# Expert phase of the mixture-of-experts layer: a deeper ring of split weights, and the first two experts' weights loaded and split by other engines

A Trainium2 kernel in raw Bass, reviewed for correctness before it was run.

## The reference

~~~python
import numpy as np
import jax
import jax.numpy as jnp
def _softmax(x, axis=-1):
    return jax.nn.softmax(x, axis=axis)
def _gelu(x):
    return jax.nn.gelu(x, approximate=True)
def _silu(x):
    return jax.nn.silu(x)
def _sigmoid(x):
    return jax.nn.sigmoid(x)
def _layernorm(x, axis=-1, eps=1e-05):
    m = jnp.mean(x, axis=axis, keepdims=True)
    v = jnp.var(x, axis=axis, keepdims=True)
    return (x - m) / jnp.sqrt(v + eps)
def _scatter_add(tgt, idx, src, axis=0):
    return tgt.at[idx].add(src)
def _segment_sum(src, seg, n):
    return jax.ops.segment_sum(src, seg, n)
kernel_name = 'mk_xattn_ffn_d1_seqx_r4_f1724b'
def setup_inputs(seed: int=0):
    np.random.seed(seed)
    _w = jnp.asarray
    def _rec_inputs():
        import jax
        import jax.numpy as jnp
        _rk = jax.random.key(seed)
        x = 0.0003765 + 1 * jax.random.normal(jax.random.fold_in(_rk, 1), (16, 256, 512), jnp.float32)
        _lenS = 256 - jax.random.randint(jax.random.fold_in(_rk, 7), (16,), 0, max(1, 256 // 4) + 1, jnp.int32)
        _lenS2 = 256 - jax.random.randint(jax.random.fold_in(_rk, 8), (16,), 0, max(1, 256 // 4) + 1, jnp.int32)
        _ctx_2048P = jax.random.normal(jax.random.fold_in(_rk, 11), (16, 16, 512), jnp.float32)
        _ctx_2048c = jax.random.dirichlet(jax.random.fold_in(_rk, 511), 0.3 * jnp.ones((16,), jnp.float32), (16, 256))
        _ctx_2048t = jnp.einsum('bsk,bkd->bsd', _ctx_2048c, _ctx_2048P)
        _ctx_2048t = _ctx_2048t * jax.lax.rsqrt(jnp.mean(jnp.square(_ctx_2048t)) + 1e-12) * 0.953939
        ctx_2048 = -0.000292821 + 1.00034 * (_ctx_2048t + 0.3 * jax.random.normal(jax.random.fold_in(_rk, 611), (16, 256, 512), jnp.float32))
        return (x, ctx_2048)
    x, ctx_2048 = _rec_inputs()
    def _L0_xattn_setup():
        import jax, jax.numpy as jnp
        import numpy as np
        key = jax.random.key(seed)
        k1, k2, k3, k4, k5 = jax.random.split(key, 5)
        B, D_MODEL, L = (2, 256, 512)
        HEAD_DIM = 8
        H = D_MODEL // HEAD_DIM
        return {'k': jax.random.normal(k1, (B, D_MODEL, L), dtype=jnp.float32), 'v': jax.random.normal(k2, (B, D_MODEL, L), dtype=jnp.float32), 'q': jax.random.normal(k3, (B, D_MODEL, L), dtype=jnp.float32), 'ssm_kernel': jax.random.normal(k4, (H, L), dtype=jnp.float32), 'D': jax.random.normal(k5, (H,), dtype=jnp.float32), 'head_dim': HEAD_DIM}
    _L0_xattn_all = _L0_xattn_setup()
    _L0_xattn_in = {k: v for k, v in _L0_xattn_all.items() if k in ('ssm_kernel', 'D')}
    del _L0_xattn_all
    def _L0_ffn_setup():
        import jax, jax.numpy as jnp
        import numpy as np
        DIM = 512
        EXPERT_DIM = 256
        N_EXPERTS = 16
        TOPK = 2
        N_SHARED = 1
        B, T = (4, 512)
        key = jax.random.key(seed)
        ks = jax.random.split(key, 9)
        s = 0.02
        return {'x': jax.random.normal(ks[0], (B, T, DIM), jnp.float32), 'router_w': jax.random.normal(ks[1], (N_EXPERTS, DIM), jnp.float32) * s, 'router_bias': jnp.zeros((N_EXPERTS,), jnp.float32), 'Wu': jax.random.normal(ks[2], (N_EXPERTS, DIM, EXPERT_DIM), jnp.float32) * s, 'Wg': jax.random.normal(ks[3], (N_EXPERTS, DIM, EXPERT_DIM), jnp.float32) * s, 'Wd': jax.random.normal(ks[4], (N_EXPERTS, EXPERT_DIM, DIM), jnp.float32) * s, 'Su': jax.random.normal(ks[5], (N_SHARED, DIM, EXPERT_DIM * TOPK), jnp.float32) * s, 'Sg': jax.random.normal(ks[6], (N_SHARED, DIM, EXPERT_DIM * TOPK), jnp.float32) * s, 'Sd': jax.random.normal(ks[7], (N_SHARED, EXPERT_DIM * TOPK, DIM), jnp.float32) * s}
    _L0_ffn_all = _L0_ffn_setup()
    _L0_ffn_in = {k: v for k, v in _L0_ffn_all.items() if k in ('router_w', 'router_bias', 'Wu', 'Wg', 'Wd', 'Su', 'Sg', 'Sd')}
    del _L0_ffn_all
    return {'x': x, 'ctx_2048': ctx_2048, 'L0_xattn_ssm_kernel': _L0_xattn_in['ssm_kernel'], 'L0_xattn_D': _L0_xattn_in['D'], 'L0_ffn_router_w': _L0_ffn_in['router_w'], 'L0_ffn_router_bias': _L0_ffn_in['router_bias'], 'L0_ffn_Wu': _L0_ffn_in['Wu'], 'L0_ffn_Wg': _L0_ffn_in['Wg'], 'L0_ffn_Wd': _L0_ffn_in['Wd'], 'L0_ffn_Su': _L0_ffn_in['Su'], 'L0_ffn_Sg': _L0_ffn_in['Sg'], 'L0_ffn_Sd': _L0_ffn_in['Sd']}
def reference(x, ctx_2048, L0_xattn_ssm_kernel, L0_xattn_D, L0_ffn_router_w, L0_ffn_router_bias, L0_ffn_Wu, L0_ffn_Wg, L0_ffn_Wd, L0_ffn_Su, L0_ffn_Sg, L0_ffn_Sd):
    import jax
    import jax.numpy as jnp
    def _L0_xattn_ref(k, v, q, ssm_kernel, D, head_dim):
        import jax, jax.numpy as jnp
        import numpy as np
        B, HD, L = k.shape
        H = HD // head_dim
        fft_size = 2 * L
        k_ = k.reshape(B, H, head_dim, L)
        v_ = v.reshape(B, H, head_dim, L)
        q_ = q.reshape(B, H, head_dim, L)
        kv = jnp.einsum('bhil,bhjl->bijhl', k_, v_)
        kv_f = jnp.fft.rfft(kv, n=fft_size)
        kernel_f = jnp.fft.rfft(ssm_kernel, n=fft_size)
        y = jnp.fft.irfft(kv_f * kernel_f, n=fft_size)[..., :L]
        out = y + kv * D[None, None, None, :, None]
        out = jnp.einsum('bijhl,bhil->bjhl', out, q_)
        out = jnp.transpose(out, (0, 2, 1, 3)).reshape(B, H * head_dim, L)
        return out.astype(k.dtype)
    def _L0_ffn_ref(x, router_w, router_bias, Wu, Wg, Wd, Su, Sg, Sd):
        import jax, jax.numpy as jnp
        import numpy as np
        DIM = 512
        EXPERT_DIM = 256
        N_EXPERTS = 16
        TOPK = 2
        N_SHARED = 1
        B, T = (4, 512)
        Bx, Tx, D = x.shape
        flat = x.reshape(Bx * Tx, D)
        logits = flat @ router_w.T
        scores = jax.nn.softmax(logits, axis=-1)
        _, topk_idx = jax.lax.top_k(logits + router_bias, TOPK)
        topk_scores = jnp.take_along_axis(scores, topk_idx, axis=-1)
        topk_scores = topk_scores / topk_scores.sum(-1, keepdims=True)
        combine = jnp.einsum('nk,nke->ne', topk_scores, jax.nn.one_hot(topk_idx, N_EXPERTS, dtype=scores.dtype))
        out = jnp.zeros_like(flat)
        for e in range(N_EXPERTS):
            h = jax.nn.silu(flat @ Wu[e]) * (flat @ Wg[e])
            out = out + combine[:, e:e + 1] * (h @ Wd[e])
        for s in range(N_SHARED):
            out = out + jax.nn.silu(flat @ Su[s]) * (flat @ Sg[s]) @ Sd[s]
        return out.reshape(Bx, Tx, D)
    x = x + _L0_xattn_ref(ctx_2048, ctx_2048, _layernorm(x, axis=-1), L0_xattn_ssm_kernel, L0_xattn_D, 8)
    x = x + _L0_ffn_ref(_layernorm(x, axis=-1), L0_ffn_router_w, L0_ffn_router_bias, L0_ffn_Wu, L0_ffn_Wg, L0_ffn_Wd, L0_ffn_Su, L0_ffn_Sg, L0_ffn_Sd)
    return x
_drawn_inputs = setup_inputs
def setup_inputs(seed=0):
    import zlib
    import numpy as np
    out = dict(_drawn_inputs(seed))
    spreads = {'L0_ffn_router_bias': (0.0, 0.8)}
    factors = {'L0_ffn_router_w': 8.0,
     'L0_ffn_Wu': 8.0,
     'L0_ffn_Wg': 8.0,
     'L0_ffn_Wd': 8.0,
     'L0_ffn_Su': 8.0,
     'L0_ffn_Sg': 8.0,
     'L0_ffn_Sd': 8.0}
    for name, (base, spread) in spreads.items():
        noise = np.random.default_rng([zlib.crc32(name.encode()), seed]).standard_normal(out[name].shape)
        drawn = base * np.exp(spread * noise) if base else spread * noise
        out[name] = jnp.asarray(drawn.astype(out[name].dtype))
    for name, factor in factors.items():
        out[name] = (out[name] * factor).astype(out[name].dtype)
    return out
~~~

## The kernel before

This version passed the check below.

Parts that the change does not touch are left out, as marked.

~~~python
from contextlib import ExitStack, contextmanager
import concourse.bass as bass
from concourse import mybir
ALU = mybir.AluOpType
ACT = mybir.ActivationFunctionType
F32 = mybir.dt.float32
F32R = mybir.dt.float32r
U32 = mybir.dt.uint32
I32 = mybir.dt.int32
AX_X = mybir.AxisListType.X
P = 128
EPS = 1e-5
HALVES = 2
def three_passes(nc, out, w_hi, w_lo, x_hi, x_lo, first, last):
    nc.tensor.matmul(out, w_hi, x_hi, start=first, stop=False)
    nc.tensor.matmul(out, w_lo, x_hi, start=False, stop=False)
    return nc.tensor.matmul(out, w_hi, x_lo, start=False, stop=last)
def f32(ap):
    return ap.bitcast(F32)
@contextmanager
def phase_semaphores(nc):
    taken = []
    def take(name):
        taken.append(nc.alloc_semaphore(name=name))
# ... lines 25 to 28 left out
class Shapes:
    def __init__(self, x, taps, router, wu):
        self.B, self.S, self.L = x.shape
        self.H = taps.shape[0]
# ... lines 33 to 48 left out
def prepare(nc, sh, taps, skip, router, taps_rev, router_T, ident, eps):
    H, L, LC, RB, E = sh.H, sh.L, sh.LC, sh.RB, sh.E
    with ExitStack() as ctx:
        take = ctx.enter_context(phase_semaphores(nc))
        raw = ctx.enter_context(nc.sbuf_tensor("taps_raw", [H, L], F32))
        rev = ctx.enter_context(nc.sbuf_tensor("taps_reversed", [H, RB], F32))
        d = ctx.enter_context(nc.sbuf_tensor("skip_weight", [H, 1], F32))
# ... lines 56 to 63 left out
        router_rows = ctx.enter_context(nc.sbuf_tensor("router_rows", [E, L], F32))
        ps = ctx.enter_context(nc.psum_tensor("router_turned", [P, LC, E], F32))
        block = ctx.enter_context(nc.Block())
        @block.sync
        def _(sp):
            sp.dma_start(raw[:, :], taps).then_inc(loaded, 16)
            sp.dma_start(d[:, :], skip.rearrange("(h a) -> h a", a=1)).then_inc(d_loaded, 16)
            sp.dma_start(router_rows[:, :], router).then_inc(router_loaded, 16)
# ... lines 72 to 75 left out
        def _(pool):
            nc.gpsimd.memset(ident[:, :], 0.0).then_inc(blank, 1)
            pool.wait_ge(blank, 1)
            nc.gpsimd.affine_select(out=ident[:, :], in_=ident[:, :], compare_op=ALU.not_equal, fill=1.0,
# ... lines 80 to 88 left out
        def _(dve):
            nc.vector.memset(eps[:, :], EPS)
            nc.vector.memset(rev[:, L:RB], 0.0).then_inc(cleared, 1)
            dve.wait_ge(loaded, 16)
            nc.vector.tensor_copy(rev[:, 0:L], raw[:, ::-1]).then_inc(turned, 1)
            dve.wait_ge(turned, 1)
            dve.wait_ge(cleared, 1)
# ... lines 96 to 99 left out
def change_rows(nc, sh, leaving, entering, x, ctx_rows, cT, qT, oT, x_mid, x_mid_normed, router_T, logits, ident, eps):
    L, LC, HB, H, C, CE, E = sh.L, sh.LC, sh.HB, sh.H, sh.C, sh.CE, sh.E
    U = 4
    NK = sh.S // P
    heads = P // C
    STEPS = sh.HT // U
    here = f"rows{leaving}{entering}"
    with ExitStack() as ctx:
        take = ctx.enter_context(phase_semaphores(nc))
        def sb(name, shape):
            return ctx.enter_context(nc.sbuf_tensor(f"{name}_{here}", shape, F32))
        def ps(name, shape=(P, L)):
            return ctx.enter_context(nc.psum_tensor(f"{name}_{here}", list(shape), F32))
# ... lines 113 to 141 left out
        def place(t, i, u):
            v = t[:, :].rearrange("p (c n) -> p c n", c=LC)
            v = v[:, :, bass.ds(i * (U // NK * H * CE) + (u // NK * H + u % NK * heads) * CE, heads * CE)]
            return v.rearrange("p c (h r) -> p c h r", r=CE)
        def keep(copy, t, src, i, u, done):
            d, s = place(t, i, u), src[:, :].rearrange("p (c h r) -> p c h r", c=LC, r=C)
            copy(d[:, :, :, 0:C], s)
            copy(d[:, :, :, C:CE], s[:, :, :, 0:CE - C]).then_inc(done, 1)
        @block.sync
        def _(sp):
# ... lines 152 to 185 left out
        def _(act):
# ... lines 187 to 190 left out
            def body(a, b):
# ... lines 192 to 206 left out
                if b is not None and leaving is not None:
                    act.wait_ge(logits_done, b + 1)
                    nc.scalar.copy(logits[:, bass.ds(b * (U * E) + leaving * sh.HT * E, U * E)], psL[:, :]).then_inc(logits_kept, 1)
                if a is not None and leaving is not None:
                    act.wait_ge(l_mean_done, a + 1)
# ... lines 212 to 226 left out
        def _(dve):
# ... lines 228 to 233 left out
            def norms(b):
# ... lines 235 to 240 left out
                for u in range(U):
                    n = b * U + u
                    if leaving is not None:
# ... lines 244 to 246 left out
                        nc.vector.tensor_scalar(l_xn[:, u, :], l_mid[:, u, :], l_mv[:, u, 0:1], l_rstd[:, u, :],
                                                ALU.subtract, ALU.mult).then_inc(normed, 1)
                    if entering is not None:
                        dve.wait_ge(rstd_done, b + 1)
                        dve.wait_ge(x_turned, n + 1)
                        nc.vector.tensor_scalar(xn[:, u, :], xin[:, u, :], mv[:, u, 0:1], rstd[:, u, :],
                                                ALU.subtract, ALU.mult).then_inc(x_normed, 1)
            def body(a, b):
                if b is not None:
# ... lines 256 to 287 left out
        def _(pe):
            def turn(out, src, done):
                for c in range(LC):
                    last = nc.tensor.transpose(out[:, c * P:(c + 1) * P], src(c), ident[:, :])
                last.then_inc(done, 1)
            def route(b, u):
                pe.wait_ge(xT_kept, b * U + u + 2)
# ... lines 295 to 333 left out
            body(0, None)
            with pe.Fori(0, STEPS - 1) as i:
                body(i + 1, i)
            body(None, STEPS - 1)
def long_convolution(nc, sh, half, taps_rev, cT, qT, gathered):
    L, LC, HB, H, C, CE, ND, NP = sh.L, sh.LC, sh.HB, sh.H, sh.C, sh.CE, sh.ND, sh.NP
    G = LC * HB
    GS = H * CE
    N = HB * NP
    ZR = gathered.shape[0] // (HALVES * (H // 2) * P)
    with ExitStack() as ctx:
        take = ctx.enter_context(phase_semaphores(nc))
        def sb(name, shape):
            return [ctx.enter_context(nc.sbuf_tensor(f"{name}{k}_conv{half}", shape, F32)) for k in range(2)]
# ... lines 348 to 352 left out
        y = [ctx.enter_context(nc.psum_tensor(f"conv_out{k}_{half}", [P, LC, 512], F32)) for k in range(2)]
        t_loaded = [sem(f"t_loaded{k}") for k in range(2)]
        prod_done = sem("prod_done")
        t_ready, conv_done, terms_done = sem("t_ready"), sem("conv_done"), sem("terms_done")
        folded, summed, holds = sem("folded"), sem("summed"), sem("holds")
        cleared, filled = sem("cleared"), sem("filled")
        ZERO_ROWS = gathered.shape[0] // (HALVES * (H // 2) * ZR)
        slots = gathered.rearrange("(n z) d -> n (z d)", z=ZR)
        zero = ctx.enter_context(nc.sbuf_tensor(f"zeros_conv{half}", [ZERO_ROWS, ZR * L], F32))
        block = ctx.enter_context(nc.Block())
        FULL = (ND - 1) * C
        def head(t, h, pattern, row=0, chunk=0):
            v = t[:, bass.ds(h * CE + (row + chunk * HB * GS), CE - row)]
            return bass.AP(tensor=v.tensor, offset=v.offset, ap=[list(v.ap[0])] + pattern)
        def terms(k):
            return z[k][:, :].rearrange("p (g t j) -> p g t j", t=C, j=C)
        @block.sync
        def _(sp):
            with sp.Fori(0, H // 2) as i:
                for k in range(2):
                    sp.wait_ge(t_ready, i * 2 + k + 1)
                    src = bass.AP(tensor=taps_rev.tensor, offset=taps_rev[bass.ds(i * 2 + k, 1), :].offset, ap=[[1, P], [1, L]])
                    sp.dma_start(traw[k][:, :], src).then_inc(t_loaded[k], 16)
        @block.gpsimd
        def _(pool):
            pool.sem_inc(folded, 2)
            def products(h, k):
                pool.wait_ge(conv_done, h + 1)
                each = kv[k][:, :].rearrange("p (g r) -> p g r", r=NP)
                nc.gpsimd.tensor_tensor(
                    each[:, :, 0:FULL].rearrange("p g (d j) -> p g d j", j=C),
                    head(cT, h, [[GS, G], [0, ND - 1], [1, C]]), head(cT, h, [[GS, G], [1, ND - 1], [1, C]]), ALU.mult)
                nc.gpsimd.tensor_tensor(each[:, :, FULL:NP], head(cT, h, [[GS, G], [1, C // 2]]),
                                        head(cT, h, [[GS, G], [1, C // 2]], C // 2), ALU.mult).then_inc(prod_done, 1)
            def fold(h, k):
                pool.wait_ge(terms_done, h + 3)
                nc.gpsimd.tensor_tensor(terms(k)[:, :, 0:C - ND, :], terms(k)[:, :, 0:C - ND, :],
                                        terms(k)[:, :, ND:C, :], ALU.add).then_inc(folded, 1)
            products(0, 0)
            products(1, 1)
            with pool.Fori(0, H // 2 - 1) as i:
                for k in range(2):
                    products(i * 2 + 2 + k, k)
# ... lines 396 to 399 left out
        def _(act):
            act.sem_inc(t_ready, 2)
            act.wait_ge(cleared, 1)
            with act.Fori(0, H // 2) as i:
                for k in range(2):
                    act.wait_ge(t_loaded[k], i * 16 + 16)
                    act.wait_ge(conv_done, i * 2 + k + 1)
                    nc.scalar.activation(toep[k][:, :], traw[k][:, ::-1], ACT.Copy).then_inc(t_ready, 1)
                act.dma_start(slots[bass.ds(i * ZERO_ROWS + half * (H // 2) * ZERO_ROWS, ZERO_ROWS), :],
                              zero[:, :]).then_inc(filled, 16)
            act.wait_ge(filled, 16 * (H // 2))
        @block.tensor
        def _(pe):
            pe.sem_inc(conv_done, 2)
            with pe.Fori(0, H // 2) as i:
                for k in range(2):
                    n = i * 2 + k + 1
                    pe.wait_ge(t_ready, n + 2)
                    pe.wait_ge(prod_done, n)
                    pe.wait_ge(terms_done, n)
                    for lc in range(LC):
                        for mc in range(lc + 1):
                            last = nc.tensor.matmul(y[k][:, lc, 0:N], toep[k][:, (lc - mc) * P:(lc - mc + 1) * P],
                                                    kv[k][:, mc * N:(mc + 1) * N], start=mc == 0, stop=mc == lc)
                    last.then_inc(conv_done, 1)
        @block.vector
        def _(dve):
            dve.sem_inc(terms_done, 2)
            nc.vector.memset(zero[:, :], 0.0).then_inc(cleared, 1)
            dve.sem_inc(summed, 2)
            def multiply(h, k):
                dve.wait_ge(conv_done, h + 3)
                dve.wait_ge(summed, h + 1)
                zt = z[k][:, :].rearrange("p (c b t j) -> p c b t j", c=LC, b=HB, j=C)
                each = y[k][:, :, 0:N].rearrange("p c (b r) -> p c b r", r=NP)
                for c in range(LC):
                    q = head(qT, h, [[GS, HB], [1, ND - 1], [1, C]], 0, c)
                    nc.vector.tensor_tensor(zt[:, c, :, 0:ND - 1, :], each[:, c, :, 0:FULL].rearrange("p b (d j) -> p b d j", j=C), q, ALU.mult)
                for row, other in ((0, C // 2), (C // 2, 0)):
                    q = head(qT, h, [[HB * GS, LC], [GS, HB], [1, C // 2]], other)
                    nc.vector.tensor_tensor(zt[:, :, :, ND - 1, row:row + C // 2], each[:, :, :, FULL:NP], q, ALU.mult)
                for d in range(1, ND - 1):
                    for lo, hi, off in ((0, C - d, d), (C - d, C, d - C)):
                        q = head(qT, h, [[HB * GS, LC], [GS, HB], [1, hi - lo]], lo)
                        last = nc.vector.tensor_tensor(zt[:, :, :, ND - 1 + d, lo + off:hi + off], each[:, :, :, d * C + lo:d * C + hi], q, ALU.mult)
                last.then_inc(terms_done, 1)
            def add_up(h, k):
                dve.wait_ge(folded, h + 3)
                dve.sem_inc(holds, 1)
                nc.vector.tensor_reduce(head(qT, h, [[GS, G], [1, C]]),
                                        terms(k)[:, :, 0:ND, :].rearrange("p g t j -> p g j t"), AX_X, ALU.add).then_inc(summed, 1)
            multiply(0, 0)
            with dve.Fori(0, H // 2 - 1) as i:
                multiply(i * 2 + 1, 1)
                add_up(i * 2, 0)
                multiply(i * 2 + 2, 0)
                add_up(i * 2 + 1, 1)
            multiply(H - 1, 1)
            add_up(H - 2, 0)
            add_up(H - 1, 1)
def experts(nc, sh, gathered, results, tile_expert, expert_end, wu, wg, wd, ident):
    L, LC, F, NT, E = sh.L, sh.LC, sh.F, sh.NT, sh.E
    FC = F // P
    W = LC * 2 * F + FC * L
    UP = LC * 2 * F
    with ExitStack() as ctx:
        take = ctx.enter_context(phase_semaphores(nc))
        def one(name, shape, dt=F32):
            return ctx.enter_context(nc.sbuf_tensor(f"{name}_expert", shape, dt))
        def pair(name, shape, dt=F32):
            return [one(f"{name}{k}", shape, dt) for k in range(2)]
        def bank2(name):
            return [ctx.enter_context(nc.psum_tensor(f"{name}{k}_expert", [P, L], F32)) for k in range(2)]
        def sem(name):
            return take(f"{name}_expert")
        def sem2(name):
            return [sem(f"{name}{k}") for k in range(2)]
        raw = pair("raw_weights", [P, W])
        w_hi, w_lo = one("weights_hi", [P, 2 * W], F32R), one("weights_lo", [P, 2 * W], F32R)
        rows = [one(f"rows{k}", [P, L]) for k in range(4)]
        xhi, xlo = pair("xT_hi", [P, LC * P], F32R), pair("xT_lo", [P, LC * P], F32R)
        gate, h = pair("gated", [P, F]), pair("hidden", [P, F])
        hhi, hlo = pair("hiddenT_hi", [P, F], F32R), pair("hiddenT_lo", [P, F], F32R)
        out = pair("out_rows", [P, L])
        psT, psU, psH, psY = bank2("turned"), bank2("up"), bank2("hidden_turned"), bank2("down")
        rows_loaded, stored, w_loaded = [sem(f"rows_loaded{k}") for k in range(4)], sem2("stored"), sem2("w_loaded")
        turned, x_hi, x_lo = sem("turned"), sem("x_hi"), sem("x_lo")
        up_done, silu_done, h_done, h_turned, h_hi, h_lo = (sem("up_done"), sem("silu_done"), sem("h_done"),
                                                            sem("h_turned"), sem("h_hi"), sem("h_lo"))
        down_done, copied = sem("down_done"), sem("copied")
        w_hi_done, w_ready, holds = sem("w_hi"), sem("w_ready"), sem("holds")
        block = ctx.enter_context(nc.Block())
        def tiles(eng, first, last, body):
            with eng.Fori(0, (last - first) // 4) as i:
                for k in range(4):
                    body(i * 4 + (first + k), (first + k) % 4)
        def run(eng, body):
            for j in (-2, -1, 0, 1):
                body(j, j % 4)
            tiles(eng, 2, 2 + (NT - 4) // 4 * 4, body)
            for j in range(2 + (NT - 4) // 4 * 4, NT + 1):
                body(j, j % 4)
        def there(j, ahead):
            return not isinstance(j, int) or 0 <= j + ahead < NT
        @block.sync
        def _(sp):
            for k in range(2):
                sp.sem_inc(stored[k], 16)
            def load(j, s):
                sp.wait_ge(turned, j + 1)
                sp.dma_start(rows[s][:, :], gathered[bass.ds(j * P, P), :]).then_inc(rows_loaded[s], 16)
            def body(j, s):
                if there(j, 5):
                    load(j + 5, (s + 5) % 4)
                if there(j, -1):
                    sp.wait_ge(copied, j + 2)
                    sp.dma_start(results[bass.ds((j - 1) * P, P), :], out[(s - 1) % 2][:, :]).then_inc(stored[(s - 1) % 2], 16)
            for j in range(3):
                load(j, j)
            run(sp, body)
            for k in range(2):
                sp.wait_ge(stored[k], 16 * ((NT + 1 - k) // 2 + 1))
        @block.scalar
        def _(act):
            act.sem_inc(copied, 2)
            def body(j, s):
                k = s % 2
                if there(j, 2):
                    act.wait_ge(turned, j + 2 + 5)
                    act.wait_ge(up_done, j + 2 + 1)
                    nc.scalar.activation(xhi[k][:, :], psT[k][:, :], ACT.Copy).then_inc(x_hi, 1)
                if there(j, 1):
                    act.wait_ge(up_done, j + 1 + 3)
                    nc.scalar.activation(gate[1 - k][:, :], psU[1 - k][:, 0:F], ACT.Silu).then_inc(silu_done, 1)
                if there(j, 0):
                    act.wait_ge(h_turned, j + 3)
                    act.wait_ge(down_done, j + 1)
                    nc.scalar.activation(hhi[k][:, :], psH[k][:, 0:F], ACT.Copy).then_inc(h_hi, 1)
                if there(j, -1):
                    act.wait_ge(down_done, j - 1 + 3)
                    act.wait_ge(stored[1 - k], (j - 1 - (1 - k)) * 8 + 16)
                    nc.scalar.copy(out[1 - k][:, :], psY[1 - k][:, :]).then_inc(copied, 1)
            run(act, body)
        @block.vector
        def _(dve):
            dve.sem_inc(x_lo, 2)
            dve.sem_inc(h_done, 2)
            dve.sem_inc(h_lo, 2)
            def body(j, s):
                k = s % 2
                if there(j, 2):
                    dve.wait_ge(x_hi, j + 2 + 1)
                    nc.vector.tensor_tensor(xlo[k][:, :], psT[k][:, :], f32(xhi[k][:, :]), ALU.subtract).then_inc(x_lo, 1)
                if there(j, 1):
                    dve.wait_ge(silu_done, j + 1 + 1)
                    dve.wait_ge(h_turned, j + 1 + 1)
                    nc.vector.tensor_tensor(h[1 - k][:, :], psU[1 - k][:, F:2 * F], gate[1 - k][:, :], ALU.mult).then_inc(h_done, 1)
                if there(j, 0):
                    dve.wait_ge(h_hi, j + 1)
                    nc.vector.tensor_tensor(hlo[k][:, :], psH[k][:, 0:F], f32(hhi[k][:, :]), ALU.subtract).then_inc(h_lo, 1)
            run(dve, body)
        @block.gpsimd
        def _(pool):
            def load(e, s):
                up = raw[s][:, 0:UP].rearrange("p (c n) -> p c n", c=LC)
                for n, w in enumerate((wu, wg)):
                    pool.dma_start(up[:, :, n * F:(n + 1) * F],
                                   w[bass.ds(e, 1)].rearrange("e (p c) n -> (e p) c n", c=LC)).then_inc(w_loaded[s], 16)
                pool.dma_start(raw[s][:, UP:W].rearrange("p (c n) -> p c n", c=FC),
                               wd[bass.ds(e, 1)].rearrange("e (p c) n -> (e p) c n", c=FC)).then_inc(w_loaded[s], 16)
            def split(e, s, wait_tiles):
                if wait_tiles:
                    end = pool.value_load(expert_end[0:1, bass.ds(e - 2, 1)], min_val=0, max_val=NT)
                    pool.wait_ge(down_done, end + 2)
                    pool.sem_inc(holds, 1)
                pool.wait_ge(w_loaded[s], (e - s) * 24 + 48)
                pool.sem_inc(holds, 1)
                to = slice(s * W, (s + 1) * W)
                nc.gpsimd.tensor_copy(w_hi[:, to], raw[s][:, :]).then_inc(w_hi_done, 1)
                pool.wait_ge(w_hi_done, e + 1)
                nc.gpsimd.tensor_tensor(w_lo[:, to], raw[s][:, :], f32(w_hi[:, to]), ALU.subtract).then_inc(w_ready, 1)
            load(0, 0)
            load(1, 1)
            def body(e, s, wait_tiles=True):
                split(e, s, wait_tiles)
                pool.wait_ge(w_ready, e + 1)
                pool.sem_inc(holds, 1)
                load(e + 2, s)
            body(0, 0, False)
            body(1, 1, False)
            with pool.Fori(0, (E - 4) // 2) as i:
                for k in range(2):
                    body(i * 2 + (2 + k), k)
            split(E - 2, 0, True)
            split(E - 1, 1, True)
        @block.tensor
        def _(pe):
            pe.sem_inc(turned, 4)
            pe.sem_inc(up_done, 2)
            pe.sem_inc(h_turned, 2)
            pe.sem_inc(down_done, 2)
            def turn(bank, src, done):
                for c, columns in enumerate(src):
                    last = nc.tensor.transpose(bank[:, c * P:(c + 1) * P], columns, ident[:, :])
                last.then_inc(done, 1)
            def products(bank, hi, lo, chunks, e, start, done):
                at = (e & 1) * W + start
                for c in range(chunks):
                    part = slice(c * P, (c + 1) * P)
                    w = bass.ds(at + c * L, L)
                    nc.tensor.matmul(bank[:, :], hi[:, part], w_hi[:, w], start=c == 0, stop=False)
                    nc.tensor.matmul(bank[:, :], lo[:, part], w_hi[:, w], start=False, stop=False)
                    last = nc.tensor.matmul(bank[:, :], hi[:, part], w_lo[:, w], start=False, stop=c == chunks - 1)
                last.then_inc(done, 1)
            def expert_of(j):
                return pe.value_load(tile_expert[0:1, bass.ds(j, 1)], min_val=0, max_val=E - 1)
            def body(j, s):
                k = s % 2
                if there(j, 2):
                    pe.wait_ge(rows_loaded[(s + 2) % 4], (j + 2 - (s + 2) % 4) * 4 + 16)
                    pe.wait_ge(x_lo, j + 2 + 1)
                    turn(psT[k], [rows[(s + 2) % 4][:, c::LC] for c in range(LC)], turned)
                if there(j, 1):
                    e = expert_of(j + 1)
                    pe.wait_ge(w_ready, e + 1)
                    pe.wait_ge(x_lo, j + 1 + 3)
                    pe.wait_ge(h_done, j + 1 + 1)
                    products(psU[1 - k], xhi[1 - k], xlo[1 - k], LC, e, 0, up_done)
                if there(j, 0):
                    pe.wait_ge(h_done, j + 3)
                    pe.wait_ge(h_lo, j + 1)
                    turn(psH[k], [h[k][:, c::FC] for c in range(FC)], h_turned)
                if there(j, -1):
                    e = expert_of(j - 1)
                    pe.wait_ge(h_lo, j - 1 + 3)
                    pe.wait_ge(copied, j - 1 + 1)
                    products(psY[1 - k], hhi[1 - k], hlo[1 - k], FC, e, UP, down_done)
            run(pe, body)
def routing(nc, sh, sb, sem, logits, bias, slots, weights, tile_expert, expert_end, sums):
    E, TT, NT, R = sh.E, sh.TT, sh.NT, P
    bias_b = sb("bias", [P, E])
    choice = sb("choice", [P, TT, E])
    top = sb("top", [P, TT, 8])
    at = sb("top_at", [P, TT, 8], U32)
    at_f = sb("top_at_f", [P, 2, TT])
    expert_i, expert_id = sb("expert_ids_i", [P, E], I32), sb("expert_ids", [P, E])
    step_i, step_at = sb("tile_steps_i", [P, NT], I32), sb("tile_steps", [P, NT])
    hot = sb("hot", [P, 2, E, TT])
    both = sb("both", [P, E, TT])
    ones, before = sb("ones", [P, P]), sb("before", [P, P])
    ones_row = sb("ones_row", [P, E * TT])
    upto = sb("upto", [P, E, TT])
# ... lines 652 to 654 left out
    KT = sh.T // R
# ... lines 656 to 672 left out
    def constants(pool):
        nc.gpsimd.iota(expert_i[:, :], [[1, E]], base=0, channel_multiplier=0).then_inc(made, 1)
        nc.gpsimd.iota(step_i[:, :], [[1, NT]], base=0, channel_multiplier=0).then_inc(made, 1)
        nc.gpsimd.memset(ones[:, :], 1.0).then_inc(made, 1)
        nc.gpsimd.memset(ones_row[:, :], 1.0).then_inc(made, 1)
        pool.wait_ge(made, 4)
        nc.gpsimd.affine_select(out=before[:, :], in_=ones[:, :], compare_op=ALU.is_gt, fill=0.0,
                                base=0, pattern=[[1, P]], channel_multiplier=-1).then_inc(made, 1)
    def exponentials(act):
        act.wait_ge(shift_done, 1)
        nc.scalar.activation(expd[:, :, :], shifted[:, :, :], ACT.Exp).then_inc(exp_done, 1)
    def count_tokens(pe):
        pe.wait_ge(made, 5)
        pe.wait_ge(both_done, 1)
        flat = both[:, :, :].rearrange("p e t -> p (e t)")
        nc.tensor.matmul(bank[0], before[:, :], flat, start=True, stop=True)
        nc.tensor.matmul(bank[1], ones[:, :], flat, start=True, stop=True).then_inc(counted, 1)
    steps = [0]
    v = nc.vector
# ... lines 692 to 695 left out
    def choose(dve):
# ... lines 697 to 701 left out
        for t in range(TT):
            last = v.max_index(at[:, t, :], top[:, t, :], choice[:, t, :])
        then(last)
        then(v.tensor_copy(at_f[:, :, :], at[:, :, 0:2].rearrange("p t k -> p k t")))
        dve.wait_ge(made, 5)
        v.tensor_copy(step_at[:, :], step_i[:, :])
# ... lines 708 to 717 left out
    def rank_tokens(dve):
        dve.wait_ge(counts_read, 2)
        then(v.tensor_tensor_scan(upto[:, :, :].rearrange("p e t -> p (e t)"), ones_row[:, :],
                                  counts[:, :, :].rearrange("p e t -> p (e t)"), 0.0, ALU.mult, ALU.add))
        then(v.tensor_tensor(rank[:, :, :], upto[:, :, :], counts[:, :, :], ALU.subtract))
        then(v.tensor_tensor(count[:, :], upto[:, :, TT - 1], rank[:, :, 0], ALU.subtract))
        then(v.tensor_scalar(full[:, :, :], step_at[:, 0:KT].unsqueeze(1).to_broadcast([P, E, KT]), float(R), None, ALU.mult))
        then(v.tensor_tensor(full[:, :, :], count[:, :].unsqueeze(2).to_broadcast([P, E, KT]), full[:, :, :], ALU.is_gt))
        then(v.tensor_reduce(tiles[:, :], full[:, :, :], AX_X, ALU.add))
        then(v.tensor_tensor_scan(tiles_upto[:, :], ones_row[:, 0:E], tiles[:, :], 0.0, ALU.mult, ALU.add))
        then(v.tensor_tensor(origin[:, :], tiles_upto[:, :], tiles[:, :], ALU.subtract))
        then(v.tensor_scalar(origin[:, :], origin[:, :], float(R), None, ALU.mult))
        then(v.tensor_tensor(origin[:, :], origin[:, :], rank[:, :, 0], ALU.subtract))
        then(v.tensor_tensor(rank[:, :, :], rank[:, :, :], before_part[:, :, :], ALU.add))
        then(v.tensor_tensor(rank[:, :, :], rank[:, :, :], origin[:, :].unsqueeze(2).to_broadcast([P, E, TT]), ALU.add))
        for k in range(2):
            last = v.tensor_tensor(picked[:, k, :, :], hot[:, k, :, :], rank[:, :, :], ALU.mult)
        then(last)
        for k in range(2):
# ... lines 737 to 739 left out
    def name_tiles(dve):
# ... lines 741 to 743 left out
        then(v.tensor_scalar(owner_f[:, :], owner_f[:, :], float(E - 1), None, ALU.min))
        v.tensor_copy(expert_end[:, :], tiles_upto[0:1, :])
        then(v.tensor_copy(tile_expert[:, :], owner_f[0:1, :]))
    def weigh(dve):
        then(v.tensor_reduce(peak[:, :], lg, AX_X, ALU.max))
        v.tensor_tensor(shifted[:, :, :], lg, peak[:, :].unsqueeze(2).to_broadcast([P, TT, E]), ALU.subtract).then_inc(shift_done, 1)
        dve.wait_ge(exp_done, 1)
        then(v.tensor_reduce(total[:, :], expd[:, :, :], AX_X, ALU.add))
        then(v.reciprocal(inverse[:, :], total[:, :]))
        then(v.tensor_tensor(score[:, :, :], expd[:, :, :], inverse[:, :].unsqueeze(2).to_broadcast([P, TT, E]), ALU.mult))
        for k in range(2):
            last = v.tensor_tensor(picked[:, k, :, :], hot[:, k, :, :], score[:, :, :].rearrange("p t e -> p e t"), ALU.mult)
# ... lines 756 to 765 left out
def shared_half(nc, sh, half, x_mid, x_normed, w, w_hi, w_lo, base, gathered, results, logits, bias,
                slots, weights, tile_expert, expert_end, out, ident):
    L, LC, R = sh.L, sh.LC, sh.R
    FS = w_hi[0].shape[2]
    FC = FS // P
    RT = R // P
    NT = sh.T // 2 // R
    TH = sh.TT // 2
    last_half = half == 1
    with ExitStack() as ctx:
        take = ctx.enter_context(phase_semaphores(nc))
        def one(name, shape, dt=F32):
            return ctx.enter_context(nc.sbuf_tensor(f"{name}_sh{half}", shape, dt))
        def pair(name, shape, dt=F32):
            return [one(f"{name}{k}", shape, dt) for k in range(2)]
        def ps(name, shape):
            return ctx.enter_context(nc.psum_tensor(f"{name}_sh{half}", shape, F32))
        def sem(name):
            return take(f"{name}_sh{half}")
        def sem2(name):
            return [sem(f"{name}{k}") for k in range(2)]
        rows = pair("rows", [P, RT, L])
# ... lines 788 to 805 left out
        else:
            NB = 4
# ... lines 808 to 821 left out
        def _(sp):
            for k in range(2):
                sp.sem_inc(stored[k], 16)
                if last_half:
                    sp.sem_inc(old_stored[k], 16)
            def load(j, s):
                sp.wait_ge(turned, j + 1)
                sp.dma_start(rows[s][:, :, :], rows_of(x_normed, j)).then_inc(rows_loaded[s], 16)
# ... lines 830 to 843 left out
            if not last_half:
                def load_weights(n):
                    sp.dma_start(stage[n][:, :, :], w[n].rearrange("(p c) n -> p c n", p=P)).then_inc(w_loaded[n], 16)
                route["load_bias"](sp)
                load_weights(0)
# ... lines 849 to 871 left out
        def _(pool):
            if not last_half:
# ... lines 874 to 877 left out
                for n in range(len(w)):
                    pool.wait_ge(w_hi_done, n + 1)
                    nc.gpsimd.tensor_tensor(w_lo[n][:, :, :], stage[n][:, :, :], f32(w_hi[n][:, :, :]), ALU.subtract).then_inc(w_lo_done, 1)
                    if n == 0:
                        route["constants"](pool)
# ... lines 883 to 894 left out
            else:
                for j in range(NT):
                    for y, loaded, read, t0 in ((old_res, old_loaded, old_finished, 0), (res, res_loaded, finished, TH)):
                        if j >= 2:
                            pool.wait_ge(read, j - 1)
                        for r in range(RT):
                            for k in range(2):
                                at = slots[:, k, t0 + j * RT + r:t0 + j * RT + r + 1]
                                pool.indirect_dma_start(out=y[j % 2][:, 2 * r + k, :], out_offset=None, in_=results,
                                                        in_offset=bass.IndirectOffsetOnAxis(ap=at, axis=0)).then_inc(loaded[j % 2], 16)
        @block.scalar
        def _(act):
            act.sem_inc(silu_done, 1)
            def high(j, s):
                act.wait_ge(turned, j + 3)
                nc.scalar.activation(xhi[s][:, :, :], psT[:, :, :], ACT.Copy).then_inc(x_hi, 1)
            def hidden(j, s):
                act.wait_ge(up_done, j + 1)
                nc.scalar.activation(gate[s][:, :], psU[:, :], ACT.Silu).then_inc(silu_done, 1)
                act.wait_ge(h_done, j + 2)
                nc.scalar.activation(hhi[s][:, :], h[s][:, :], ACT.Copy).then_inc(h_hi, 1)
            if last_half:
                high(0, 0)
                high(1, 1)
            else:
                for n in range(len(w)):
                    act.wait_ge(w_loaded[n], 16)
                    nc.scalar.activation(w_hi[n][:, :, :], stage[n][:, :, :], ACT.Copy).then_inc(w_hi_done, 1)
                    if n < 2:
                        high(n, n)
# ... lines 925 to 937 left out
        def _(dve):
# ... lines 939 to 943 left out
            def low(j, s):
                dve.wait_ge(x_hi, j + 1)
                nc.vector.tensor_tensor(xlo[s][:, :, :], psT[:, :, :], f32(xhi[s][:, :, :]), ALU.subtract).then_inc(x_lo, 1)
            def hidden(j, s):
                dve.wait_ge(silu_done, j + 2)
                dve.wait_ge(gate_done, j + 1)
                nc.vector.tensor_tensor(h[s][:, :], psG[:, :], gate[s][:, :], ALU.mult).then_inc(h_done, 1)
                dve.wait_ge(h_hi, j + 1)
                nc.vector.tensor_tensor(hlo[s][:, :], h[s][:, :], f32(hhi[s][:, :]), ALU.subtract).then_inc(h_lo, 1)
            def add_result(dst, src, y, k, t, done):
                for r in range(RT):
                    last = nc.vector.scalar_tensor_tensor(out=dst[:, r, :], in0=y[:, 2 * r + k, :], scalar=weights[:, k, bass.ds(t + r, 1)],
                                                          in1=src[:, r, :], op0=ALU.mult, op1=ALU.add)
                last.then_inc(done, 1)
            def old_rows(j, s):
                dve.wait_ge(base_loaded[s], (j - s) * 8 + 16)
# ... lines 960 to 1005 left out
        def _(pe):
            pe.sem_inc(turned, 2)
            def turn(j, s):
# ... lines 1009 to 1013 left out
                last.then_inc(turned, 1)
            def up(j, s):
                pe.wait_ge(x_lo, j + 2)
                for n, (bank, done) in enumerate(((psU, up_done), (psG, gate_done))):
# ... lines 1018 to 1020 left out
                    for fc in range(FC):
                        f = slice(fc, FS, FC)
                        for c in range(LC):
                            last = three_passes(nc, bank[:, fc * R:(fc + 1) * R], w_hi[n][:, c, f], w_lo[n][:, c, f],
                                                xhi[s][:, c, :], xlo[s][:, c, :], c == 0, c == LC - 1)
                    last.then_inc(done, 1)
            def down(j, s):
                if not last_half:
# ... lines 1029 to 1057 left out
def program(nc, x, context, taps, skip, router, bias, wu, wg, wd, su, sg, sd, out):
# ... lines 1059 to 1061 left out
    def dram(name, shape):
        return nc.dram_tensor(name, shape, F32).ap()
# ... lines 1064 to 1066 left out
    with ExitStack() as ctx:
        def sb(name, shape, dt=F32, scope=ctx):
            return scope.enter_context(nc.sbuf_tensor(name, shape, dt))
# ... lines 1070 to 1086 left out
_INS = ['x', 'ctx_2048', 'L0_xattn_ssm_kernel', 'L0_xattn_D', 'L0_ffn_router_w', 'L0_ffn_router_bias',
        'L0_ffn_Wu', 'L0_ffn_Wg', 'L0_ffn_Wd', 'L0_ffn_Su', 'L0_ffn_Sg', 'L0_ffn_Sd']
def kernel(**inputs):
# ... lines 1090 to 1095 left out
    for name in _INS:
        a = _np.ascontiguousarray(inputs[name])
        arrays[f"in_{name}"] = a
        args.append(nc.dram_tensor(f"in_{name}", a.shape, _mybir.dt.from_np(a.dtype), kind="ExternalInput").ap())
    out = nc.dram_tensor("out", inputs["x"].shape, _mybir.dt.from_np(_np.dtype("float32")), kind="ExternalOutput").ap()
# ... lines 1101 to 1104 left out
~~~

## The change

The change lets weight preparation run further ahead of the matmuls. The split weights `w_hi` and `w_lo` get four expert slots instead of two, so GpSimd waits only for the tiles of the expert four places back before it reuses a slot. To shorten the start, SP loads the weights of experts 0 and 1, ScalarE rounds them to `w_hi`, and VectorE forms `w_lo`. GpSimd takes over from expert 2, still with two raw buffers.

~~~diff
--- before.py
+++ after.py
@@ -460,8 +460,9 @@
 def experts(nc, sh, gathered, results, tile_expert, expert_end, wu, wg, wd, ident):
     L, LC, F, NT, E = sh.L, sh.LC, sh.F, sh.NT, sh.E
     FC = F // P
     W = LC * 2 * F + FC * L
+    WS = 4
     UP = LC * 2 * F
     with ExitStack() as ctx:
         take = ctx.enter_context(phase_semaphores(nc))
         def one(name, shape, dt=F32):
@@ -474,16 +475,17 @@
             return take(f"{name}_expert")
         def sem2(name):
             return [sem(f"{name}{k}") for k in range(2)]
         raw = pair("raw_weights", [P, W])
-        w_hi, w_lo = one("weights_hi", [P, 2 * W], F32R), one("weights_lo", [P, 2 * W], F32R)
+        w_hi, w_lo = one("weights_hi", [P, WS * W], F32R), one("weights_lo", [P, WS * W], F32R)
         rows = [one(f"rows{k}", [P, L]) for k in range(4)]
         xhi, xlo = pair("xT_hi", [P, LC * P], F32R), pair("xT_lo", [P, LC * P], F32R)
         gate, h = pair("gated", [P, F]), pair("hidden", [P, F])
         hhi, hlo = pair("hiddenT_hi", [P, F], F32R), pair("hiddenT_lo", [P, F], F32R)
         out = pair("out_rows", [P, L])
         psT, psU, psH, psY = bank2("turned"), bank2("up"), bank2("hidden_turned"), bank2("down")
         rows_loaded, stored, w_loaded = [sem(f"rows_loaded{k}") for k in range(4)], sem2("stored"), sem2("w_loaded")
+        first_loaded, first_hi = sem2("first_loaded"), sem("first_hi")
         turned, x_hi, x_lo = sem("turned"), sem("x_hi"), sem("x_lo")
         up_done, silu_done, h_done, h_turned, h_hi, h_lo = (sem("up_done"), sem("silu_done"), sem("h_done"),
                                                             sem("h_turned"), sem("h_hi"), sem("h_lo"))
         down_done, copied = sem("down_done"), sem("copied")
@@ -500,8 +502,15 @@
             for j in range(2 + (NT - 4) // 4 * 4, NT + 1):
                 body(j, j % 4)
         def there(j, ahead):
             return not isinstance(j, int) or 0 <= j + ahead < NT
+        def load_weights(dma_start, e, s, done):
+            up = raw[s][:, 0:UP].rearrange("p (c n) -> p c n", c=LC)
+            for n, w in enumerate((wu, wg)):
+                dma_start(up[:, :, n * F:(n + 1) * F],
+                          w[bass.ds(e, 1)].rearrange("e (p c) n -> (e p) c n", c=LC)).then_inc(done, 16)
+            dma_start(raw[s][:, UP:W].rearrange("p (c n) -> p c n", c=FC),
+                      wd[bass.ds(e, 1)].rearrange("e (p c) n -> (e p) c n", c=FC)).then_inc(done, 16)
         @block.sync
         def _(sp):
             for k in range(2):
                 sp.sem_inc(stored[k], 16)
@@ -513,10 +522,12 @@
                     load(j + 5, (s + 5) % 4)
                 if there(j, -1):
                     sp.wait_ge(copied, j + 2)
                     sp.dma_start(results[bass.ds((j - 1) * P, P), :], out[(s - 1) % 2][:, :]).then_inc(stored[(s - 1) % 2], 16)
+            load_weights(sp.dma_start, 0, 0, first_loaded[0])
             for j in range(3):
                 load(j, j)
+            load_weights(sp.dma_start, 1, 1, first_loaded[1])
             run(sp, body)
             for k in range(2):
                 sp.wait_ge(stored[k], 16 * ((NT + 1 - k) // 2 + 1))
         @block.scalar
@@ -538,8 +549,11 @@
                 if there(j, -1):
                     act.wait_ge(down_done, j - 1 + 3)
                     act.wait_ge(stored[1 - k], (j - 1 - (1 - k)) * 8 + 16)
                     nc.scalar.copy(out[1 - k][:, :], psY[1 - k][:, :]).then_inc(copied, 1)
+            for e in range(2):
+                act.wait_ge(first_loaded[e], 48)
+                nc.scalar.activation(w_hi[:, e * W:(e + 1) * W], raw[e][:, :], ACT.Copy).then_inc(first_hi, 1)
             run(act, body)
         @block.vector
         def _(dve):
             dve.sem_inc(x_lo, 2)
@@ -556,43 +570,45 @@
                     nc.vector.tensor_tensor(h[1 - k][:, :], psU[1 - k][:, F:2 * F], gate[1 - k][:, :], ALU.mult).then_inc(h_done, 1)
                 if there(j, 0):
                     dve.wait_ge(h_hi, j + 1)
                     nc.vector.tensor_tensor(hlo[k][:, :], psH[k][:, 0:F], f32(hhi[k][:, :]), ALU.subtract).then_inc(h_lo, 1)
+            for e in range(2):
+                to = slice(e * W, (e + 1) * W)
+                dve.wait_ge(first_hi, e + 1)
+                nc.vector.tensor_tensor(w_lo[:, to], raw[e][:, :], f32(w_hi[:, to]), ALU.subtract).then_inc(w_ready, 1)
             run(dve, body)
         @block.gpsimd
         def _(pool):
             def load(e, s):
-                up = raw[s][:, 0:UP].rearrange("p (c n) -> p c n", c=LC)
-                for n, w in enumerate((wu, wg)):
-                    pool.dma_start(up[:, :, n * F:(n + 1) * F],
-                                   w[bass.ds(e, 1)].rearrange("e (p c) n -> (e p) c n", c=LC)).then_inc(w_loaded[s], 16)
-                pool.dma_start(raw[s][:, UP:W].rearrange("p (c n) -> p c n", c=FC),
-                               wd[bass.ds(e, 1)].rearrange("e (p c) n -> (e p) c n", c=FC)).then_inc(w_loaded[s], 16)
+                pool.wait_ge(w_ready, e - 1)
+                pool.sem_inc(holds, 1)
+                load_weights(pool.dma_start, e, s % 2, w_loaded[s % 2])
             def split(e, s, wait_tiles):
                 if wait_tiles:
-                    end = pool.value_load(expert_end[0:1, bass.ds(e - 2, 1)], min_val=0, max_val=NT)
+                    end = pool.value_load(expert_end[0:1, bass.ds(e - WS, 1)], min_val=0, max_val=NT)
                     pool.wait_ge(down_done, end + 2)
                     pool.sem_inc(holds, 1)
-                pool.wait_ge(w_loaded[s], (e - s) * 24 + 48)
+                pool.wait_ge(w_loaded[s % 2], (e - s % 2) * 24)
                 pool.sem_inc(holds, 1)
                 to = slice(s * W, (s + 1) * W)
-                nc.gpsimd.tensor_copy(w_hi[:, to], raw[s][:, :]).then_inc(w_hi_done, 1)
-                pool.wait_ge(w_hi_done, e + 1)
-                nc.gpsimd.tensor_tensor(w_lo[:, to], raw[s][:, :], f32(w_hi[:, to]), ALU.subtract).then_inc(w_ready, 1)
-            load(0, 0)
-            load(1, 1)
+                nc.gpsimd.tensor_scalar(w_hi[:, to], raw[s % 2][:, :], 1.0, None, ALU.mult).then_inc(w_hi_done, 1)
+                pool.wait_ge(w_hi_done, e - 1)
+                nc.gpsimd.tensor_tensor(w_lo[:, to], raw[s % 2][:, :], f32(w_hi[:, to]), ALU.subtract).then_inc(w_ready, 1)
             def body(e, s, wait_tiles=True):
                 split(e, s, wait_tiles)
-                pool.wait_ge(w_ready, e + 1)
-                pool.sem_inc(holds, 1)
                 load(e + 2, s)
-            body(0, 0, False)
-            body(1, 1, False)
-            with pool.Fori(0, (E - 4) // 2) as i:
-                for k in range(2):
-                    body(i * 2 + (2 + k), k)
-            split(E - 2, 0, True)
-            split(E - 1, 1, True)
+            load(2, 2)
+            load(3, 3)
+            body(2, 2, False)
+            body(3, 3, False)
+            with pool.Fori(0, (E - 2 * WS) // WS) as i:
+                for k in range(WS):
+                    body(i * WS + (WS + k), k)
+            for k in range(WS):
+                e = E - WS + k
+                split(e, k, True)
+                if e + 2 < E:
+                    load(e + 2, k)
         @block.tensor
         def _(pe):
             pe.sem_inc(turned, 4)
             pe.sem_inc(up_done, 2)
@@ -602,9 +618,9 @@
                 for c, columns in enumerate(src):
                     last = nc.tensor.transpose(bank[:, c * P:(c + 1) * P], columns, ident[:, :])
                 last.then_inc(done, 1)
             def products(bank, hi, lo, chunks, e, start, done):
-                at = (e & 1) * W + start
+                at = (e & (WS - 1)) * W + start
                 for c in range(chunks):
                     part = slice(c * P, (c + 1) * P)
                     w = bass.ds(at + c * L, L)
                     nc.tensor.matmul(bank[:, :], hi[:, part], w_hi[:, w], start=c == 0, stop=False)
~~~

## The check

The check is the build for the chip, then a run in the instruction-level simulator with its race detector on. The run must end, and the outputs must be finite and agree with the reference within bounds. The ways it can end:

A. it passes
B. a data race: two accesses to the same memory (SBUF, PSUM or DRAM) that nothing orders, a PSUM bank conflict among them
C. a semaphore race: a wait that different increments can meet, or an increment or clear that is not ordered with a wait and can change what the wait sees
D. deadlock or hang: instructions wait on each other for ever, whether the build finds the cycle, the simulator stops, or the run times out
E. NaN or inf turns up in an output or on the way
F. wrong values: finite, but they differ from the reference by more than the check allows
G. a read of memory that was never written or still holds another tile's data, or an access out of bounds
H. the build refuses the kernel: no space, an operand or instruction that the hardware rules do not allow, or a check of the builder such as low-precision accumulation
I. the chip stops the program with an error

## The review, before the run

Sizes used: L=512, LC=4, F=256, FC=2, so W=3072; E=16 and WS=4. NT is not shown; about 80 is assumed.

**Raw buffers.** SP fills `raw[0]` and `raw[1]` with three DMAs each, 48 on `first_loaded[e]`, and ScalarE waits for 48. VectorE waits `first_hi >= e + 1`, reads `raw[e]`, then increments `w_ready`. GpSimd's `load(2)` waits `w_ready >= 1` and `load(3)` waits `w_ready >= 2`. Each refill therefore follows both the ScalarE and the VectorE read, and the SP write before them. Later `load(e + 2)` waits `w_ready >= e + 1`, the end of `split(e)`, as before.

**`w_ready` has two producers.** VectorE gives 1 and 2. GpSimd increments only after `load(3)` has seen 2, because both loads precede `body(2, ...)`. The increments are thus ordered, and the matmul wait `w_ready >= e + 1` cannot be met by the wrong one.

**`w_loaded`.** The wait is `(e - s % 2) * 24`. Experts 2 and 3 need 48, 4 and 5 need 96, 6 and 7 need 144. These equal 48 per load on each parity. `w_hi_done` counts from expert 2, so `e - 1` is right.

**Trips.** Before the loop come loads 2 and 3, then splits 2 and 3 with loads 4 and 5. The loop runs (16-8)/4 = 2 trips: splits 4 to 11, loads 6 to 13. The tail does splits 12 to 15 and loads 14 and 15. Nothing is missed or repeated, and every DMA is waited for.

**Slot reuse.** `split(e)` writes slot e mod 4 after `down_done >= expert_end[e - 4] + 2`. TensorE starts `down_done` at 2, so this means every tile of expert e-4 has finished. An expert with no tiles passes at once, but the slot's writers are already ordered by `w_ready`. TensorE reads slot `e & (WS - 1)`. The largest column is 3·3072 + 2048 + 512 + 512 = 12288, exactly the width.

**Deadlock.** TensorE issues the up product of tile t+2 before the down product of tile t. GpSimd now waits for an expert four back instead of two back, which is strictly looser than the version that passed. At the start, SP's row loads wait at most `turned >= 3`, and TensorE gives 4 first. So expert 1's load is issued, ScalarE and VectorE finish their splits, and their pipelines begin. No cycle is left.

**SBUF, the place of least trust.** Per partition, `w_hi` and `w_lo` take 96 KiB, raw 24, rows 8, xT 8, gate and hidden 4, hiddenT 4, out 4: 148 KiB. The shared expert's six split tensors stay alive for the second half, about 48 KiB. Logits, slots, identity and small tables add about 4. The total is near 200 KiB. The Trainium skill's SBUF page leaves about 208 KiB after the descriptor scratch. It fits if `cT` and `qT` have been freed. The allocation code in `program` is not shown, but its `scope=ctx` argument suggests scoped buffers. With both held, the old version would already need at least 248 KiB.

**Instructions and dtypes.** The SP loads are plain fp32 copies, so no cast is asked of that queue. ScalarE Copy into F32R and VectorE subtract into F32R both occur in code that passed. GpSimd `tensor_scalar` times 1.0 replaces `tensor_copy`. The output dtype is still F32R, so the high part is still rounded and `w_lo` takes the remainder.

**PSUM and numerics.** The banks, flags and three-pass products are unchanged.

**End of phase.** `rows_loaded`, `first_loaded`, `w_loaded` and `stored` all reach a waited final count, so no DMA completion is left outstanding when the phase ends.

Chances: A 86%, B 2%, C 3%, D 2%, E 0.5%, F 1.5%, G 1%, H 3.5%, I 0.5%.

Forecast: A

## The result

The version passed the check.

## Which parts matter

Each of these was run through the same check:

- the change without its part at lines 517 to 542 (from `for j in range(3):`) of the kernel before: deadlocked ("DeadlockException: Deadlock detected! / simulate(): machine quiescent with 10 timeline(s) still parked — deadlock: /   core 0 I-4604: parked on SemWait { wait: SyncWait { sync_type: semaphore, id: 111, ant_name: Some("turned_expert"), wait_mode: sem_ge_imm, wait_value: Some(7), wait_reg: None }, receive_overhead_ns: 0 }")
- the change without its part at lines 564 to 606 (from `up = raw[s][:, 0:UP].rearrange("p (c n) -> p c n", c=LC)`) of the kernel before: failed with a data race ("RaceCondition: Single-core race (core 0) / WRITE(raw_weights0_expert) without proper synchronization with prior op WRITE(raw_weights0_expert) that updates first_loaded0_expert to 16, but this WRITE only waited on first_loaded0_expert >= 0 since its last clear or decrement (177 increments before that are not counted). Both are SDMA packets (numbered per (queue, engine) ring, over the whole run, in the order their producers registered them): prior is packets on HWDGE queue of SP (qSPDynamicHW) engines 0,1,2,3,4,5,6,7,8,9,10,11,12,13,14,15 (#256 on engine 0")

## Why

The version passed the whole check. The two runs with a part left out, both of which kept VectorE's split, show that the SP and ScalarE part and the part with GpSimd and the slot index in `products` depend on each other. Neither run isolates a single wait.

**Refilling the raw buffers.** SP fills `raw[0]` and `raw[1]`, ScalarE and VectorE read them, and GpSimd then writes them again. The order rests on `pool.wait_ge(w_ready, e - 1)` in `load`. For expert 2 the wait is for 1, which VectorE gives only when its subtraction of expert 0 has completed. That subtraction follows `first_hi >= 1`, which follows `first_loaded[0] >= 48`, so SP's write and both reads are covered. With the GpSimd part reverted, and with it the slot index in `products`, the old `load(0, 0)` writes `raw[0]` with no wait. The race detector then named two writes to `raw_weights0_expert` and a missing wait on `first_loaded0_expert`. Dropping only the new wait was not run.

**DMA counts.** Three DMAs share one semaphore. The Trainium skill's DMA page warns that intermediate counts do not say which bytes have landed. Here 48 is the full total of what has been issued. On the GpSimd side, the wait for expert 4 is for 96, the total of loads 2 and 4. Load 6 on that semaphore is issued only after `split(4, ...)`.

**Renumbered waits.** `w_hi_done` now starts at expert 2, so the wait is `e - 1`. Had it stayed `e + 1`, expert 2 would wait for 3 when one increment exists, and GpSimd would stop. Had the `w_loaded` wait kept its `+ 48`, expert 2 would wait for 96 with only 48 issued. Neither slip was run.

**The producers of experts 0 and 1.** The run without the SP loads and the ScalarE split deadlocked on `turned_expert` at 7. Two waits ask for 7: SP's `load(6, ...)` in `body(1)` and ScalarE's `body(0)`. ScalarE stops earlier, in `body(-1)`, on `up_done >= 3`, so by the code the parked waiter is SP.

TensorE starts `turned` at 4 and turns tiles 0 and 1, which makes 6. Still in its `body(-1)`, before the turn of tile 2 in `body(0)`, it waits for `w_ready`. VectorE should supply `w_ready`, but before its main loop it waits for `first_hi >= 1`, which nothing increments in that run. GpSimd is held at `load(2, 2)` by the same `w_ready`. The message names only one parked timeline; the rest of this chain comes from the code.

**Slot reuse.** `expert_end[0:1, bass.ds(e - WS, 1)]`, `s * W` and `(e & (WS - 1)) * W` agree on four slots. TensorE issues a tile's up product before its down product, so `down_done >= end + 2` covers every read of the old slot. Leaving `(e & 1)` in `products` would make expert 2 read expert 0's slot; that was not run alone.

**Two producers of `w_ready`.** VectorE gives 1 and 2. GpSimd's first increment comes after `load(3, 3)` has waited for 2. The count therefore still names the expert.

**Space.** The build accepted the kernel, so the extra 48 KiB per partition fits.

The evidence does not settle other routings. When TensorE waits for the first tile of expert e, the last two tiles have not been through their down product. `split(e)` can therefore proceed only if experts e-3 to e-1 hold at least two tiles between them, or no more tiles are due than are done. The old ring, with the same exception, needed two tiles of expert e-1 alone. Input that breaks this was not run.

## On a chip

The simulator pass does not show that GpSimd's `tensor_scalar` by 1.0 into an F32R output rounds on the chip as it does in the simulator; nothing shown settles that. By the Trainium skill's SBUF page, VectorE instructions with two SBUF inputs and GpSimd instructions that read SBUF block each other on a shared port, so the real overlap is open, though that costs only time.

## The review in hindsight

The forecast was right. The deciding steps were the chain from `first_loaded` through `first_hi` to `w_ready` ahead of GpSimd's loads, and the observation that both early loads precede `body(2, ...)`, which keeps the two producers of `w_ready` in order. The run with the GpSimd part reverted fails on that raw buffer. The startup argument, that row loads wait at most for 3 and TensorE gives 4, also holds.

The SBUF estimate was marked as the least certain point because the allocation in `program` is left out; the build closed it.

One statement was too broad: "No cycle is left." The comparison with the old ring was sound and enough for this input, since the four-slot wait is looser than the one that passed. It does not show freedom from deadlock for every routing. The order of `body` in TensorE shows this: the up product of tile j+1 stands before the down product of tile j-1, so the ring needs at least two tiles among the three preceding experts once any expert before those three holds a tile.

## What to carry to other kernels

When the first items of a pipeline move to other engines, recount every wait that was numbered from item 0, and check that the first refill of each buffer waits for the new reader and the new writer. Where one semaphore gets a second producer, look for a wait that keeps the second silent until the first has finished. Treat the moved producers and the adjusted consumer as one edit: here the change without the SP and ScalarE part deadlocked, and without the GpSimd part it raced.
